# A change to a kernel

A Trainium2 kernel in raw Bass. Each change is traced through the code before it is run; then its result is given, and at the end why.

## The inputs

From the reference program:

~~~python
kernel_name = 'mk_decoder_postln_d1_seqx_r8_82f4a5'
~~~

The reference program's inputs, by name, type and shape:

~~~text
x: float32 [16, 64, 512]
ctx_4096: float32 [16, 64, 512]
pos_BxS2: int32 [16, 64]
mask_BxSxS2_ik0: int32 [16, 64, 64]
L0_attn_Wq: float32 [512, 512]
L0_attn_Wk: float32 [512, 128]
L0_attn_Wv: float32 [512, 128]
L0_attn_Wo: float32 [512, 512]
L0_xattn_Wq: float32 [512, 4096]
L0_xattn_Wk: float32 [512, 1024]
L0_xattn_Wv: float32 [512, 1024]
L0_xattn_Wo: float32 [4096, 512]
L0_ffn_weight: float32 [512, 512]
L0_ffn_bias: float32 [512]
L0_ffn_centroids: float32 [64, 512]
L0_ffn_assignments: int32 [512]
~~~

## The kernel

This version passes the check below. Parts that the changes do not touch are left out, as marked.

~~~python
from contextlib import ExitStack
import concourse.bass as bass
from concourse import mybir
F32 = mybir.dt.float32
F32R = mybir.dt.float32r
I32 = mybir.dt.int32
ALU = mybir.AluOpType
ACT = mybir.ActivationFunctionType
AX = mybir.AxisListType
P = 128
B, S, E = 16, 64, 512
T = B * S // P
EC = E // P
# ... lines 14 to 20 stand in the diff
NEG2 = -1e9 * D2 ** 0.5
UN = 4
U = G2 * UN
# ... lines 24 to 26 left out
def bcast(ap, axis, n):
    v = ap.unsqueeze(axis)
    shape = list(v.shape)
    shape[axis] = n
    return v.broadcast_to(shape)
def decoder_layer(nc, x, ctx_in, pos, mask, w1q, w1k, w1v, w1o, w2q, w2k, w2v, w2o,
                  fw, fbias, fcent, fassign, c_ident, c_causal, c_rope1, c_rope2, out):
    stack = ExitStack()
    with stack:
        def sb(name, n, dt=F32, p=P):
            return stack.enter_context(nc.sbuf_tensor(name, [p, n], dt))
        def sem(name):
            return stack.enter_context(nc.semaphore(name))
        arena_r = sb("arena_r", 8192 + 25088, F32R)
        arena_f = sb("arena_f", 5120 + 4096 + 1024 + 7680)
        ident = sb("ident", P)
        causal = sb("causal", S, I32)
# ... lines 44 to 47 left out
        class Carver:
            def __init__(self, arena, at):
                self.arena, self.at = arena, at
            def take(self, n):
                v = self.arena[:, self.at:self.at + n]
                self.at += n
                return v
        def parts(carver, n):
            return [carver.take(n), carver.take(n)]
        def cut(ap, **kw):
            names = list(kw)
            return ap.rearrange(f"p ({' '.join(names)}) -> p {' '.join(names)}", **kw)
        r = Carver(arena_r, 0)
        xT = [cut(v, c=EC, n=B * S) for v in parts(r, EC * B * S)]
        r1, r2, r3 = (Carver(arena_r, r.at) for _ in range(3))
        f = Carver(arena_f, 0)
        raw = f.take(5120)
        res = cut(f.take(T * E), t=T, n=E)
        cs = cut(f.take(T * P), t=T, n=P)
        f1, f2, f3 = (Carver(arena_f, f.at) for _ in range(3))
# ... lines 68 to 77 stand in the diff
        x_st = f1.take(E)
# ... lines 79 to 84 stand in the diff
        x1n = arena_f[:, 17408:17920]
        w1_raw = cut(raw[:, 0:EC * (E + 2 * KV1)], c=EC, n=E + 2 * KV1)
        w1out_raw = cut(raw[:, EC * (E + 2 * KV1):5120], c=HG, n=E)
        r3.at = r2.at
        w2q_s = [cut(v, c=EC, j=2, f=2, n=P) for v in parts(r2, EC * HG * D2)]
        w2kv_s = [cut(v, c=EC, n=2 * D2) for v in parts(r2, EC * 2 * D2)]
        w2o_s = [cut(v, h=HG, n=E) for v in parts(r2, HG * E)]
        cT = [cut(v, t=T, c=EC, n=P) for v in parts(r2, EC * B * S)]
        qT2 = [cut(v, j=2, b=4, h=2, q=S) for v in parts(r2, HG * 2 * P)]
        r2.take(4 * P)
        v2 = [[cut(v, i=2, n=D2) for v in parts(r2, 2 * D2)] for _ in range(2)]
        pT2 = [cut(v, i=2, n=2 * P) for v in parts(r2, 4 * P)]
        at2 = [cut(v, h=HG, n=2 * P) for v in parts(r2, HG * 2 * P)]
# ... lines 98 to 144 left out
        banks = [psum(f"bank{i}")[:] for i in range(4)]
# ... lines 146 to 154 left out
        d_ident, d_w1o, d_x, d_const, d_res = sem("d_ident"), sem("d_w1o"), sem("d_x"), sem("d_const"), sem("d_res")
# ... lines 156 to 161 left out
        s_w1h, s_w1l, s_init, s_dinit = sem("s_w1h"), sem("s_w1l"), sem("s_init"), sem("s_dinit")
        s_w1oh, s_w1ol = sem("s_w1oh"), sem("s_w1ol")
        s_gate = sem("s_gate")
        s_xT, s_xh, s_xl = sem("s_xT"), sem("s_xh"), sem("s_xl")
        s_q, s_kv = sem("s_q"), sem("s_kv")
# ... lines 167 to 173 stand in the diff
        s_pv, s_ah, s_al, s_wo = sem("s_pv"), sem("s_ah"), sem("s_al"), sem("s_wo")
        s_res, s_ln, s_lp, s_x1n = sem("s_res"), sem("s_ln"), sem("s_lp"), sem("s_x1n")
# ... lines 176 to 199 left out
        ACT_TILES = range(4)
        XB = (0, 1, 2, 3, 3, 4, 3, 4)
        KB = (6, 5, 5)
        DB = (0, 1, 0, 1, 3, 4, 2, 5)
        PASSES = ((0, 0), (0, 1), (1, 0))
        def is_unit(u):
            return u < U if isinstance(u, int) else True
        def starts_with(u):
            return isinstance(u, int) and u == 0
        def turns_ctx(u):
# ... lines 210 to 212 left out
        def is_first(t):
            return isinstance(t, int) and t == 0
# ... lines 215 to 222 left out
        def f32(ap):
            return ap.bitcast(F32)
# ... lines 225 to 241 left out
        def turn_of(g, c):
            j, ahead = (c + 1) % 2, c + 2 + c % 2
# ... lines 244 to 246 left out
        def _(sp):
# ... lines 248 to 253 left out
            sp.dma_start(ident[:], c_ident).then_inc(d_ident, 16)
            sp.dma_start(pos_i[:], pos).then_inc(d_pos, 16)
            for w, at in ((w1k, E), (w1v, E + KV1)):
                sp.dma_start(w1_raw[:, :, at:at + KV1], w.rearrange("(c p) n -> p c n", p=P)).then_inc(d_w1kv, 16)
            sp.dma_start(rope1[:], c_rope1).then_inc(d_const, 16)
            sp.dma_start(causal[:], c_causal).then_inc(d_const, 16)
            next_x(1)
            w1o_v = w1o.rearrange("(g h d) n -> g d h n", g=G1, h=HG)
            for g in range(G1):
                sp.dma_start(w1out_raw[D1 * g:D1 * g + D1, :, :], w1o_v[g]).then_inc(d_w1o, 16)
# ... lines 264 to 266 left out
            def stage_v(t, first):
# ... lines 268 to 270 left out
                for b in range(2):
                    for h in range(2):
# ... lines 273 to 279 stand in the diff
            load_mask(0)
            sp.wait_ge(r_table, 2)
            for table, half_ in ((cosT, 0), (sinT, S)):
                for h in range(2):
                    sp.dma_start(table[S * h:S * h + S, :], turned[half_:half_ + S, :]).then_inc(d_table, 16)
# ... lines 285 to 291 left out
            def load_q(g):
                sp.dma_start(w2q_raw, wq_v[:, :, bass.ds(g * HG * D2, HG * D2)]).then_inc(d_w2q, 16)
# ... lines 294 to 358 left out
            sp.wait_ge(s_w1l, EC + 1)
            sp.wait_ge(s_w1ol, HG)
# ... lines 361 to 384 left out
            sp.dma_start(bias_b, fbias.rearrange("(o n) -> o n", o=1).broadcast_to([P, E])).then_inc(d_bias, 16)
# ... lines 386 to 389 left out
            sp.dma_start(assign_i, fassign.rearrange("(o n) -> o n", o=1).broadcast_to([NC, E])).then_inc(d_assign, 16)
# ... lines 391 to 399 left out
        def _(pe):
# ... lines 401 to 406 left out
            TX, BQ, BKV, TR, SB, BO = banks[0], banks[1], banks[2], banks[3:5], banks[5:7], banks[7]
# ... lines 408 to 415 left out
            def b_stage(t, first):
                pe.wait_ge(s_xl, t + 1)
                for c in range(EC):
                    if first:
                        pe.wait_ge(s_w1l, c + 1)
                    for n, (a, b) in enumerate(PASSES):
                        mm = pe.matmul(BQ[:], xt[a][:, c, :], w1[b][:, c, 0:E], start=(c == 0 and n == 0),
                                       stop=(c == EC - 1 and n == 2))
                mm.then_inc(s_q, 1)
            def kv_stage(t, first):
                if first:
                    pe.wait_ge(s_w1l, EC + 1)
# ... lines 428 to 436 stand in the diff
                    mm = pe.transpose(TR[u % 2][:, i * P:(i + 1) * P], p1[u][:, i * P:(i + 1) * P], ident[:])
                mm.then_inc(s_pt, 1)
            def pv_stage(v, half_, first):
                if half_ == 0:
                    if first:
                        pe.wait_ge(r_table, 2)
# ... lines 443 to 449 stand in the diff
                            mm = pe.matmul(BO[:, 2 * P * b:2 * P * (b + 1)], vpad[a][:, b, j * P:(j + 1) * P],
                                           pT1[k][:, b, j, :, :].rearrange("p a n -> p (a n)"),
                                           start=(j == 0 and n == 0 and b == 0), stop=(j == 3 and n == 2),
# ... lines 453 to 476 stand in the diff
                    pe.wait_ge(s_w1ol, HG)
                product(out_bank(v)[:], lambda a, c: at1[a][:, c, :, :].rearrange("p b q -> p (b q)"),
# ... lines 479 to 496 stand in the diff
                if i is not None:
                    pe.wait_ge(s_rk, i + 1)
                    pe.wait_ge(s_vr, i + 1)
                for c in range(EC):
                    mm = pe.transpose(bank[:, c * P:(c + 1) * P], x1n[:, c * P:(c + 1) * P], ident[:])
# ... lines 502 to 508 stand in the diff
                    mm.then_inc(r_turn, 1)
            def first_steps():
                b_stage(0, True)
# ... lines 512 to 518 stand in the diff
                s_stage(i, (0, 1), not old)
                if not following:
                    pv_stage(v, 0, False)
                    pv_stage(v, 1, False)
                    x1_stage(w, i)
                    s_stage(i, (2, 3), False)
# ... lines 525 to 554 stand in the diff
                return product(BQ2[j][:, 2 * P * f:2 * P * (f + 1)], lambda a, e: w2q_s[a][:, e, j, f, :],
                               lambda b, e: xT[b][:, e, tok], EC)
# ... lines 557 to 560 left out
            def q_turn(k, j, cp, f, chunks=range(EC)):
                if chunks[0] == 0:
                    pe.wait_ge(c_rq, 2 * k + f - 1)
                tok = slice(4 * cp * P, 4 * cp * P + 4 * P)
                for e in chunks:
                    for n, (a, b) in enumerate(PASSES):
# ... lines 567 to 594 left out
            def pv(u, c, first):
# ... lines 596 to 600 left out
                for i in range(2):
                    bank = (BO2, BS2)[i]
                    pe.wait_ge(c_pl, 2 * u + i + 1)
                    for n, (a, b) in enumerate(PASSES):
                        for s in range(2):
                            rows = slice(S * s, S * s + S)
# ... lines 607 to 678 left out
            pe.wait_ge(d_ident, 16)
# ... lines 680 to 696 left out
            pe.wait_ge(s_cp, 4 * T)
# ... lines 698 to 720 left out
            pe.wait_ge(s_pl, 4 * T)
# ... lines 722 to 845 left out
            pe.wait_ge(s_dinit, 6)
# ... lines 847 to 861 left out
        def _(act):
            def copy(dst, src, done):
                act.activation(dst, src, ACT.Copy).then_inc(done, 1)
            def x_high(t):
                act.wait_ge(s_xT, t + 1)
                copy(xt[0], banks[1][:].rearrange("p (c n) -> p c n", c=EC), s_xh)
            for c in range(EC):
                act.dma_start(w1_raw[:, c, 0:E], w1q[c * P:(c + 1) * P, :]).then_inc(d_w1q[c], 16)
            x_high(0)
            for c in range(EC):
                act.wait_ge(d_w1q[c], 16)
                copy(w1[0][:, c, 0:E], w1_raw[:, c, 0:E], s_w1h)
            act.wait_ge(d_w1kv, 32)
            copy(w1[0][:, :, E:], w1_raw[:, :, E:], s_w1h)
            def w1out_high(h):
                act.wait_ge(d_w1o, 16 * G1)
                copy(w1out[0][:, h, :], w1out_raw[:, h, :], s_w1oh)
            def table_copy(n):
                act.wait_ge(r_turn, n + 1)
                copy(turned[:, 512 * n:512 * n + 512], banks[7 * n][:], r_table)
            def p_high(v, u, first):
# ... lines 883 to 889 stand in the diff
                if not first:
                    act.wait_ge(s_wo, v)
                copy(at1[0], banks[7][:].rearrange("p (b a q) -> p a b q", b=2, a=4), s_ah)
# ... lines 893 to 929 stand in the diff
                    act.wait_ge(s_pv, i)
                copy(v_blocks(vpad[0]), v_st, s_vh)
            def x1_keep(w):
# ... lines 933 to 947 stand in the diff
                    at_high(v, False)
                    expo(i, 0)
                    expo(i, 1)
# ... lines 951 to 987 stand in the diff
                copy(xT[0][:, :, bass.ds(w * P, P)], bank[:].rearrange("p (c n) -> p c n", c=EC), s_x1h)
            def wq_high(g, h):
                if isinstance(g, int) and g == 0:
                    act.wait_ge(d_w2q, 16)
                else:
                    act.wait_ge(d_w2half[h // 2], 16 * g)
                copy(head_of(w2q_s[0], h), raw_head(g, h), c_wqh)
            def wkv_high(g, i):
                act.wait_ge(d_w2kv, 32 * (g + 1))
                copy(w2kv_s[0][:, 2 * i:2 * i + 2, :], w2kv_raw[:, 2 * i:2 * i + 2, :], c_wkh)
            def wo_high(g, h):
                act.wait_ge(d_w2o, 16 * (g + 1))
                copy(w2o_s[0][:, h, :], w2o_raw[:, h, :], c_woh)
# ... lines 1001 to 1030 left out
            def slot(u, g, c):
# ... lines 1032 to 1039 left out
                if c == 0:
                    if starts_with(u):
                        act.wait_ge(s_wo, T)
# ... lines 1043 to 1181 left out
        def _(pool):
            pool.memset(f32(vpad[0]), 0.0).then_inc(s_init, 1)
            pool.memset(f32(vpad[1]), 0.0).then_inc(s_init, 1)
            pool.memset(half[:], -0.5).then_inc(s_init, 1)
            pool.memset(half8, -0.5).then_inc(s_dinit, 1)
# ... lines 1187 to 1200 stand in the diff
                if not first:
                    pool.wait_ge(s_pt, 4 * v + u - 3)
                pool.tensor_tensor(cut(p1[u], b=8, k=S), cut(sc1[u % 2], b=8, k=S), bcast(mx1[u], 2, S),
                                   ALU.subtract).then_inc(s_sub, 1)
            def norm(v, u):
                pool.wait_ge(s_rc, 4 * v + u + 1)
                pool.tensor_tensor(cut(p1[u], b=8, k=S), cut(p1[u], b=8, k=S), bcast(sm1[u], 2, S),
                                   ALU.mult).then_inc(s_pn, 1)
# ... lines 1209 to 1211 left out
            def query_sum(t):
                pool.wait_ge(s_rq, t + 1)
# ... lines 1214 to 1225 stand in the diff
                                   ALU.subtract).then_inc(s_vl, 1)
# ... lines 1227 to 1234 stand in the diff
                v, w = i - 1, i - 2
                sub(i, 0, not old)
                if not following:
                    wq_low(0, 2)
                sub(i, 1, not old)
                if not following:
# ... lines 1241 to 1243 left out
                    sub(i, 2, False)
                    norm(i, 1)
                    sub(i, 3, False)
# ... lines 1247 to 1259 stand in the diff
            def sum_first(u, j):
                pool.wait_ge(c_rq, 2 * u + j + 1)
                a, b = u1q_first, u2q_first
                pool.tensor_tensor(a[:, 0, j, :], a[:, 0, j, :], b[:, 1, j, :], ALU.subtract)
                pool.tensor_tensor(a[:, 1, j, :], a[:, 1, j, :], b[:, 0, j, :], ALU.add).then_inc(c_qs, 1)
            def sum_q(k):
                pool.wait_ge(c_rq, 2 * k + 2)
                pool.tensor_tensor(u1q[:, 0], u1q[:, 0], u2q[:, 1], ALU.subtract).then_inc(c_qs, 1)
                pool.tensor_tensor(u1q[:, 1], u1q[:, 1], u2q[:, 0], ALU.add).then_inc(c_qs, 1)
            def sum_k(u):
                pool.wait_ge(c_rk, u + 1)
                pool.tensor_tensor(u1k, u1k, u2k, ALU.add).then_inc(c_ks, 1)
            def wq_low(g, h):
                pool.wait_ge(c_wqh, 4 * g + h + 1)
                pool.tensor_tensor(head_of(w2q_s[1], h), raw_head(g, h), f32(head_of(w2q_s[0], h)),
                                   ALU.subtract).then_inc(c_wql, 1)
            def wkv_low(g, i):
                cs_ = slice(2 * i, 2 * i + 2)
                pool.wait_ge(c_wkh, 2 * g + i + 1)
                pool.tensor_tensor(w2kv_s[1][:, cs_, :], w2kv_raw[:, cs_, :], f32(w2kv_s[0][:, cs_, :]),
                                   ALU.subtract).then_inc(c_wkl, 1)
            def wo_low(g, h):
                pool.wait_ge(c_woh, 4 * g + h + 1)
                pool.tensor_tensor(w2o_s[1][:, h, :], w2o_raw[:, h, :], f32(w2o_s[0][:, h, :]),
                                   ALU.subtract).then_inc(c_wol, 1)
            def shift(u):
# ... lines 1286 to 1288 left out
                pool.tensor_tensor(cut(p2, b=8, k=S), cut(sc2, b=8, k=S), bcast(mx2, 2, S),
                                   ALU.subtract).then_inc(c_sub, 1)
            def normalise(u):
                pool.wait_ge(c_rc, u + 1)
                pool.tensor_tensor(cut(p2, b=8, k=S), cut(p2, b=8, k=S), bcast(sm2, 2, S),
                                   ALU.mult).then_inc(c_pn, 1)
# ... lines 1295 to 1363 left out
            pool.tensor_tensor(bias_s[S:P], bias_b[S:P], f32(bias_s[S:P]), ALU.subtract).then_inc(f_bl, 1)
# ... lines 1365 to 1372 left out
            def mean_pair(n):
                a, b = ACT_PAIRS[n]
                pool.wait_ge(h_s, b)
                pool.tensor_scalar(nmean[:, a:b], sums[:, a:b], -1.0 / E, None, ALU.mult).then_inc(h_m, 1)
            def root_pair(n):
                a, b = ACT_PAIRS[n]
                pool.wait_ge(h_q, b)
                pool.tensor_scalar(var8[:, a:b], var8[:, a:b], 1.0 / E, EPS, ALU.mult, ALU.add).then_inc(h_v, 1)
# ... lines 1381 to 1383 left out
                pool.tensor_tensor(nmean[:, a:b], nmean[:, a:b], rstd8[:, a:b], ALU.mult).then_inc(h_v, 1)
            def finish(t):
# ... lines 1386 to 1388 left out
                pool.tensor_scalar(nmean[:, t:t + 1], mv8[:, 2 * t:2 * t + 1], rstd8[:, t:t + 1], -1.0,
                                   ALU.mult, ALU.mult).then_inc(f_nm, 1)
# ... lines 1391 to 1399 left out
        def _(dve):
            def low(dst, src, high, done):
                dve.tensor_tensor(dst, src, f32(high), ALU.subtract).then_inc(done, 1)
            def hold():
                dve.sem_inc(s_gate, 1)
            def x_low(t):
                dve.wait_ge(s_xh, t + 1)
                low(xt[1], banks[1][:].rearrange("p (c n) -> p c n", c=EC), xt[0], s_xl)
            def rope_q(t, first):
                q = banks[1][:].rearrange("p (h d) -> p h d", h=H1)
# ... lines 1410 to 1416 stand in the diff
                dve.tensor_tensor(t2[:, :, 1:D1:2], q[:, :, 0:D1:2], sin, ALU.mult).then_inc(s_rq, 1)
            def rope_k(t, first):
                k = banks[2][:, 0:KV1].rearrange("p (h d) -> p h d", h=G1)
# ... lines 1420 to 1439 stand in the diff
            def residual(v):
                return res[:, bass.ds(v, 1), :].rearrange("p t n -> p (t n)")
            def add1(v):
                dve.wait_ge(s_wo, v + 1)
                dve.tensor_tensor(residual(v), out_bank(v)[:], residual(v), ALU.add).then_inc(s_res, 1)
            def stats1(w):
                dve.wait_ge(s_res, w + 1)
                hold()
                dve.bn_stats(st6, residual(w)).then_inc(s_ln, 1)
            def moments1(w):
                dve.wait_ge(s_ln, 3 * w + 1)
                hold()
                dve.bn_aggr(mv, st6).then_inc(s_ln, 1)
                dve.wait_ge(s_ln, 3 * w + 2)
                dve.tensor_scalar(mv[:, 1:2], mv[:, 1:2], EPS, None, ALU.add).then_inc(s_ln, 1)
            def norm1(w):
                dve.wait_ge(s_lp, w + 1)
                if not is_first(w):
                    dve.wait_ge(s_x1c, w)
                dve.tensor_scalar(x1n, residual(w), mv[:, 0:1], rstd, ALU.subtract, ALU.mult).then_inc(s_x1n, 1)
            def x1_low(w, bank=banks[2]):
# ... lines 1461 to 1539 stand in the diff
                low(w1[1][:, c, 0:E], w1_raw[:, c, 0:E], w1[0][:, c, 0:E], s_w1l)
# ... lines 1541 to 1547 stand in the diff
                low(cT[1][:, t, :, :], ctx_bank(t)[:].rearrange("p (c n) -> p c n", c=EC),
                    cT[0][:, t, :, :], c_xl)
            def rope_first(u, j):
# ... lines 1551 to 1554 left out
                tok = slice(2 * u * P, 2 * u * P + 2 * P)
                dve.tensor_tensor(u1q_first[:, :, j, :], q, bcast(cosT[:, tok], 1, 2), ALU.mult)
                dve.tensor_tensor(u2q_first[:, :, j, :], q, bcast(sinT[:, tok], 1, 2), ALU.mult).then_inc(c_rq, 1)
            def rope2_q(k, cp, f):
# ... lines 1559 to 1563 left out
                dve.tensor_tensor(u2q[:, f], banks[f][:], sinT[:, tok], ALU.mult).then_inc(c_rq, 1)
            def rope2_k(u, c, first):
# ... lines 1566 to 1569 left out
                t1, t2 = (w.rearrange("p (i f d) -> p i f d", i=2, f=2) for w in (u1k, u2k))
# ... lines 1571 to 1574 left out
                dve.tensor_tensor(t2[:, :, 1, :], k[:, :, 0, :], sin, ALU.mult).then_inc(c_rk, 1)
            def add_out(v, c, i):
                dve.wait_ge(c_wo, 2 * v + i + 1)
                y = res[:, 2 * c + i, :]
                dve.tensor_tensor(y, banks[6 + i][:], y, ALU.add).then_inc(c_acc, 1)
# ... lines 1580 to 1592 left out
            def aggregate(t, n):
# ... lines 1594 to 1597 left out
                dve.tensor_scalar(var8[:, t:t + 1], mv8[:, 2 * t + 1:2 * t + 2], EPS, None, ALU.add).then_inc(f_var, 1)
            def masked_max2(u, c):
                sc = cut(sc2, h=2, n=4 * S)
# ... lines 1601 to 1604 left out
                dve.copy_predicated(sc, bcast(mask_i[:, c * 4 * S:(c + 1) * 4 * S], 1, 2),
                                    bcast(neg2.broadcast_to([P, 4 * S]), 1, 2)).then_inc(c_cp, 1)
                dve.wait_ge(c_cp, u + 1)
                dve.tensor_reduce(mx2, cut(sc2, b=8, k=S), AX.X, ALU.max).then_inc(c_mx, 1)
            def total2(v):
                dve.wait_ge(c_ex, v + 1)
                dve.tensor_reduce(sm2, cut(p2, b=8, k=S), AX.X, ALU.add).then_inc(c_sum, 1)
# ... lines 1612 to 1671 left out
            def values_low(u, c):
                dve.wait_ge(c_vh, u + 1)
                low(v2[c % 2][1], banks[2][:].rearrange("p (i n) -> p i n", i=2)[:, :, D2:2 * D2], v2[c % 2][0], c_vl)
# ... lines 1675 to 1680 left out
            tile_steps(T - 2)
            tile_steps(T - 1)
# ... lines 1683 to 1689 stand in the diff
            p_low(v, 0)
            total(v, 3)
            p_low(v, 1)
            ctx_low(0)
            ctx_low(1)
            p_low(v, 2)
            p_low(v, 3)
            rope_first(0, 1)
            stats1(v - 1)
            moments1(v - 1)
            norm1(v - 1)
            at_low(v)
            rope2_k(0, 0, True)
            add1(v)
            stats1(v)
            dve.tensor_tensor(pair_sum[:], ident[:, 0:NC], ident[:, NC:P], ALU.add).then_inc(f_ps, 1)
            moments1(v)
            x1_low(v - 1, banks[7])
            norm1(v)
            values_low(0, 0)
# ... lines 1710 to 1716 stand in the diff
                slot(u, 0, u)
            with dve.Fori(1, G2 - 2) as g:
# ... lines 1719 to 1723 left out
            def norm_tile(t):
                dve.wait_ge(f_pow, t + 1)
                dve.tensor_scalar(res[:, t, :], res[:, t, :], mv8[:, 2 * t:2 * t + 1], rstd8[:, t:t + 1],
                                  ALU.subtract, ALU.mult).then_inc(f_xn, 1)
# ... lines 1728 to 1734 left out
            def dots_max(n):
# ... lines 1736 to 1739 left out
                dve.tensor_scalar(ndmax[:, a:b], ndmax[:, a:b], -INV_TEMPERATURE, None, ALU.mult).then_inc(f_mx, 1)
            def find_hits(n):
                a, b = GROUPS[n]
                dve.wait_ge(f_ex, n + 1)
                dve.scalar_tensor_tensor(hits[:, a:b, :], bcast(tot8[:, a:b], 2, NC), THRESHOLD, dots[:, a:b, :],
                                         ALU.mult, ALU.is_lt).then_inc(f_hot, 1)
# ... lines 1746 to 1754 left out
            def pick(t):
                dve.wait_ge(f_sel, 1 + sum(t >= b for _, b in GROUPS))
                dve.wait_ge(f_dense, t + 1)
                dve.scalar_tensor_tensor(picked[t], banks[DB[t]][:], qsel[:, t:t + 1], res[:, t, :],
                                         ALU.mult, ALU.add).then_inc(f_z, 1)
# ... lines 1760 to 1842 left out
            def choose(t):
# ... lines 1844 to 1846 left out
                dve.copy_predicated(res[:, t, :], row_i, picked[t]).then_inc(f_r, 1)
# ... lines 1848 to 1858 left out
            dve.tensor_scalar(res[:, T - 1, :], res[:, T - 1, :], mv8[:, 2 * T - 2:2 * T - 1], rstd8[:, T - 1:T],
                              ALU.subtract, ALU.mult).then_inc(f_xn, 1)
# ... lines 1861 to 1894 left out
        args.append(nc.dram_tensor(name, a.shape, _mybir.dt.from_np(a.dtype), kind="ExternalInput").ap())
# ... lines 1896 to 1899 left out
~~~

## The check

Each version is built for the chip and then run in the instruction-level simulator with its race detector on. The run must end, and the outputs must be finite and agree with the reference within bounds. A version can fail by a data race, a semaphore race, a deadlock, NaN or inf, wrong values, a read of memory that it has not written, or a refusal by the build. The simulator fills memory that was never written with NaN and refuses most reads of bytes that still belong to an earlier tile. The race detector takes semaphore waits and drains, with what follows from them, as order. Queue order serves between TensorE's matmuls and transposes, except in the row-tile case below; on another engine it does not order a compute instruction's write after an earlier compute instruction's read, whatever the distance. It also counts as data races, when nothing orders them, two engines on one PSUM bank and 32-partition quadrant, reads included; two matmuls from different row tiles of one tiling mode into one bank and quadrant; and two Pool instructions in which different Q7 cores both read or both write the same 16 partitions, the cores being counted from each operand's start partition. A wait on an engine's compute instruction covers its earlier compute instructions. Most reads of SBUF or PSUM bytes last written under another tensor's name are refused, padding included.

## Change 1, to the kernel above

~~~diff
--- before.py
+++ after.py
@@ -14,7 +14,7 @@
 H1, G1, D1 = 32, 8, 16
 KV1 = G1 * D1
 SCALE1 = 1.0 / D1 ** 0.5
-NEG1 = -1e38
+BAR = -2.0 ** 120
 H2, G2, D2 = 32, 8, 128
 HG = H2 // G2
 SCALE2 = 1.0 / D2 ** 0.5
@@ -68,10 +68,12 @@
         w1 = [cut(v, c=EC, n=E + 2 * KV1) for v in parts(r1, EC * (E + 2 * KV1))]
         w1out = [cut(v, c=HG, n=E) for v in parts(r1, HG * E)]
         xt = [cut(v, c=EC, n=P) for v in parts(r1, EC * P)]
-        stack_q = cut(r1.take(H1 * 64), h=H1, r=64)
-        stack_k = cut(r1.take(G1 * 128), g=G1, r=128)
-        qT1 = cut(r1.take(16 * P), b=2, j=16, q=S)
-        kT1 = cut(r1.take(G1 * P), g=G1, n=P)
+        choose = cut(r1.take(P), j=2, q=S)
+        bars = cut(r1.take(512), x=8, k=S)
+        r1.take(4 * 608)
+        qT1 = [cut(v, b=2, e=HG, q=S) for v in parts(r1, HG * P)]
+        kT1 = [cut(v, b=2, i=4, k=S) for v in parts(r1, 4 * P)]
+        r1.take(1024)
         vpad = [cut(v, b=2, n=640) for v in parts(r1, 2 * 640)]
         pT1 = [cut(v, b=2, j=4, a=2, n=P) for v in parts(r1, G1 * 2 * P)]
         at1 = [cut(v, a=4, b=2, q=S) for v in parts(r1, 4 * P)]
@@ -79,6 +81,8 @@
         t1q, t2q = f1.take(E), f1.take(E)
         t1k, t2k = f1.take(KV1), f1.take(KV1)
         v_raw = f1.take(KV1)
+        spread = f1.take(4 * 144)
+        spread_k = cut(spread, i=4, x=144)[:, :, 0:P].rearrange("p i (g r) -> p i g r", g=2)[:, :, :, 0:D1]
         v_st = cut(f1.take(2 * G1 * D1), b=2, j=4, x=2 * D1)
         sc1 = [f1.take(512), f1.take(512)]
         p1 = [f1.take(512) for _ in range(4)]
@@ -167,7 +171,7 @@
         s_rq, s_rk, s_qs, s_ks = sem("s_rq"), sem("s_rk"), sem("s_qs"), sem("s_ks")
         s_qh, s_ql, s_kh, s_kl = sem("s_qh"), sem("s_ql"), sem("s_kh"), sem("s_kl")
         s_vr, s_vh, s_vl = sem("s_vr"), sem("s_vh"), sem("s_vl")
-        s_qk, s_qke = sem("s_qk"), sem("s_qke")
+        s_qt, s_kt, s_bar = sem("s_qt"), sem("s_kt"), sem("s_bar")
         s_s, s_cp, s_mx, s_sub = sem("s_s"), sem("s_cp"), sem("s_mx"), sem("s_sub")
         s_ex, s_sum, s_rc, s_pn = sem("s_ex"), sem("s_sum"), sem("s_rc"), sem("s_pn")
         s_pt, s_ph, s_pl = sem("s_pt"), sem("s_ph"), sem("s_pl")
@@ -273,7 +277,7 @@
                         sp.dma_start(v_st[S * h:S * h + S, b, :, D1 * h:D1 * h + D1],
                                      v_raw[S * b:S * b + S].rearrange("p (j x) -> p j x", x=2 * D1)
                                      [:, :, D1 * h:D1 * h + D1]).then_inc(d_v, 16)
-            sp.wait_ge(s_dinit, 6)
+            sp.wait_ge(s_dinit, 4)
             stage_v(0, True)
             next_x(2)
             sp.dma_start(res, x.rearrange("(t p) n -> p t n", p=P)).then_inc(d_res, 16)
@@ -428,9 +432,7 @@
                 product(BKV[:, 0:2 * KV1], lambda a, c: xt[a][:, c, :],
                         lambda b, c: w1[b][:, c, E:E + 2 * KV1], EC).then_inc(s_kv, 1)
             def pt_stage(v, u):
-                if u < 2:
-                    pe.wait_ge(s_qke, 6 * v + 5 + u)
-                else:
+                if u >= 2 or not is_first(v):
                     pe.wait_ge(s_pl, 4 * v + u - 1)
                 pe.wait_ge(s_pn, 4 * v + u + 1)
                 for i in range(4):
@@ -443,7 +445,7 @@
                     pe.wait_ge(s_vl, v + 1)
                     if not first:
                         pe.wait_ge(s_res, v)
-                pe.wait_ge(s_pl, 4 * v + 2 * half_ + 2)
+                pe.wait_ge(s_pl, 4 * v + 3 + half_)
                 for j in range(2 * half_, 2 * half_ + 2):
                     for n, (a, k) in enumerate(PASSES):
                         for b in range(2):
@@ -453,24 +455,21 @@
                                            skip_group_check=True)
                 if half_ == 1:
                     mm.then_inc(s_pv, 1)
-            QK = (TX, TR[0], TR[1])
-            def qk_stage(t, first):
-                pe.wait_ge(s_ql, t + 1)
+            def q_turns(t):
+                pe.wait_ge(s_qs, t + 1)
+                if not is_first(t):
+                    pe.wait_ge(s_kl, t)
                 if isinstance(t, int) and t == 1:
                     pe.wait_ge(r_table, 1)
-                for j, (kind, n) in enumerate((("q", 0), ("q", 1), ("k", 0), ("q", 2), ("q", 3), ("k", 1))):
-                    if j == 2:
-                        pe.wait_ge(s_kl, t + 1)
-                    if j >= 3:
-                        pe.wait_ge(s_qke, 6 * t + j - 2)
-                    elif j > 0 and not first:
-                        pe.wait_ge(s_pl, 4 * t - 2 + j)
-                    for i in range(4):
-                        m = 4 * n + i
-                        src = f32(stack_q[:, 2 * m:2 * m + 2, :].rearrange("p h r -> p (h r)")) \
-                            if kind == "q" else f32(stack_k[:, m, :])
-                        mm = pe.transpose(QK[j % 3][:, i * P:(i + 1) * P], src, ident[:])
-                    mm.then_inc(s_qk, 1)
+                for e in range(HG):
+                    mm = pe.transpose(TX[:, e * P:(e + 1) * P], t1q.rearrange("p (g r) -> p g r", g=G1)[:, :, e * D1:(e + 1) * D1], ident[:])
+                mm.then_inc(s_qt, 1)
+            def k_turns(t):
+                pe.wait_ge(s_ks, t + 1)
+                pe.wait_ge(s_ql, t + 1)
+                for i in range(4):
+                    mm = pe.transpose(TX[:, i * P:(i + 1) * P], spread[:, i * P:(i + 1) * P], ident[:])
+                mm.then_inc(s_kt, 1)
             def wo_stage(v, t, first):
                 pe.wait_ge(s_al, v + 1)
                 if first:
@@ -479,18 +478,28 @@
                         lambda b, c: w1out[b][:, 2 * (c % 2) + c // 2, :], 4).then_inc(s_wo, 1)
             def s_stage(t, units, first):
                 even, odd = units
-                pe.wait_ge(s_qke, 6 * t + 3 + 3 * (even // 2))
+                heads = slice(even, even + 2)
                 if even >= 2 or not first:
                     pe.wait_ge(s_cp, 4 * t + odd - 1)
-                for i in range(4):
-                    g = 4 * (even // 2) + i
-                    for b in range(2):
+                else:
+                    pe.wait_ge(s_bar, 2)
+                for u in units:
+                    rows = slice(S * (u % 2), S * (u % 2) + S)
+                    pe.matmul(SB[u % 2], choose[rows].rearrange("p j q -> p (j q)"),
+                              bars[rows].rearrange("p x k -> p (x k)"), start=True, stop=False,
+                              skip_group_check=True)
+                if even == 0:
+                    pe.wait_ge(s_ql, t + 1)
+                    pe.wait_ge(s_kl, t + 1)
+                for b in range(2):
+                    for n, (a, c) in enumerate(PASSES):
                         for u in units:
                             rows = slice(S * (u % 2), S * (u % 2) + S)
-                            mm = pe.matmul(SB[u % 2][:, (4 * b + i) * S:(4 * b + i + 1) * S],
-                                           qT1[rows, b, 2 * g:2 * g + 2, :].rearrange("p j q -> p (j q)"),
-                                           kT1[rows, g, b * S:(b + 1) * S], start=True, stop=True)
-                            if i == 3 and b == 1:
+                            mm = pe.matmul(SB[u % 2][:, 4 * S * b:4 * S * b + 4 * S],
+                                           qT1[a][rows, b, heads, :].rearrange("p e q -> p (e q)"),
+                                           kT1[c][rows, b, :, :].rearrange("p i k -> p (i k)"),
+                                           start=False, stop=(n == 2), skip_group_check=True)
+                            if b == 1 and n == 2:
                                 mm.then_inc(s_s, 1)
             def x1_stage(w, i, bank=BKV):
                 pe.wait_ge(s_x1n, w + 1)
@@ -502,7 +511,7 @@
                 mm.then_inc(s_x1T, 1)
             def table_turn():
                 pe.wait_ge(d_cs, 16 * T)
-                pe.wait_ge(s_qke, 6)
+                pe.wait_ge(s_kl, 1)
                 for n in range(2):
                     for t in range(4):
                         mm = pe.transpose((TX, BO)[n][:, t * P:(t + 1) * P], cs[:, 4 * n + t, :], ident[:])
@@ -512,7 +521,8 @@
                 kv_stage(0, True)
                 pe.wait_ge(s_rq, 1)
                 a_stage(1)
-                qk_stage(0, True)
+                q_turns(0)
+                k_turns(0)
             def tile_steps(i):
                 following, ahead, old, oldest = tile_stages(i)
                 v, w = i - 1, i - 2
@@ -525,30 +535,31 @@
                     wo_stage(v, i, False)
                     return
                 b_stage(i + 1, False)
-                s_stage(i, (2, 3), not old)
                 if oldest:
                     x1_stage(w, i)
+                s_stage(i, (2, 3), not old)
                 if old:
                     pv_stage(v, 0, not oldest)
                     pv_stage(v, 1, not oldest)
                 else:
                     table_turn()
-                pt_stage(i, 0)
+                q_turns(i + 1)
                 if oldest:
                     pe.wait_ge(s_x1l, i - 1)
                 else:
                     pe.wait_ge(s_rk, i + 1)
                     pe.wait_ge(s_vr, i + 1)
                 kv_stage(i + 1, False)
-                pt_stage(i, 1)
+                pt_stage(i, 0)
                 if ahead:
                     pe.wait_ge(s_rq, i + 2)
                     a_stage(i + 2)
+                pt_stage(i, 1)
+                k_turns(i + 1)
                 if old:
                     wo_stage(v, i, not oldest)
                 pt_stage(i, 2)
                 pt_stage(i, 3)
-                qk_stage(i + 1, False)
             BQ2, BKV2, TR2, BS2, BO2 = banks[0:2], banks[2], banks[3], banks[4:6], banks[6:8]
             def q_proj(c, j, f):
                 tok = slice(2 * c * P, 2 * c * P + 2 * P)
@@ -883,7 +894,7 @@
                 act.wait_ge(s_pt, 4 * v + u + 1)
                 if u == 0 and not first:
                     act.wait_ge(s_pv, v)
-                copy(pT1[0][:, :, 2 * (u // 2):2 * (u // 2) + 2, u % 2, :],
+                copy(pT1[0][:, :, 2 * (u % 2):2 * (u % 2) + 2, u // 2, :],
                      banks[3 + u % 2][:].rearrange("p (b j n) -> p b j n", b=2, j=2), s_ph)
             def at_high(v, first):
                 act.wait_ge(s_pv, v + 1)
@@ -893,37 +904,26 @@
             def expo(v, u):
                 act.wait_ge(s_sub, 4 * v + u + 1)
                 act.activation(p1[u], p1[u], ACT.Exp, scale=SCALE1).then_inc(s_ex, 1)
-            def first_high(t):
-                act.wait_ge(s_qs, t + 1)
+            def q_high(t):
+                act.wait_ge(s_qt, t + 1)
                 if not is_first(t):
-                    act.wait_ge(s_qk, 6 * t)
-                copy(stack_q.rearrange("p h (a b d) -> p h a b d", a=2, b=2)[:, :, 0],
-                     bcast(t1q.rearrange("p (h d) -> p h d", h=H1), 2, 2), s_qh)
+                    act.wait_ge(s_s, 4 * t)
+                copy(qT1[0].rearrange("p b e q -> p e b q"),
+                     banks[0][:].rearrange("p (e b q) -> p e b q", e=HG, b=2), s_qh)
             def key_high(t):
-                act.wait_ge(s_ks, t + 1)
-                copy(stack_k.rearrange("p g (a b d) -> p g a b d", a=4, b=2)[:, :, :, 0],
-                     bcast(t1k.rearrange("p (g d) -> p g d", g=G1), 2, 4), s_kh)
+                act.wait_ge(s_kt, t + 1)
+                copy(kT1[0].rearrange("p b i k -> p i b k"),
+                     banks[0][:].rearrange("p (i b k) -> p i b k", i=4, b=2), s_kh)
+            def scores_copy1(v, u, first):
+                act.wait_ge(s_s, 4 * v + u + 1)
+                if u >= 2 or not first:
+                    act.wait_ge(s_sub, 4 * v + u - 1)
+                copy(sc1[u % 2], banks[5 + u % 2][:], s_cp)
             def value_raw(t):
                 act.wait_ge(s_rk, t + 1)
                 if not is_first(t):
                     act.wait_ge(s_vl, t)
                 copy(v_raw, banks[2][:, KV1:2 * KV1], s_vr)
-            def turned_copies(t):
-                n_q = n_k = 0
-                if not is_first(t):
-                    act.wait_ge(s_s, 4 * t)
-                for j, kind in enumerate("qqkqqk"):
-                    act.wait_ge(s_qk, 6 * t + j + 1)
-                    if j == 3 and is_first(t):
-                        x_high(1)
-                    src = banks[(0, 3, 4)[j % 3]][:].rearrange("p (g n) -> p g n", g=4)
-                    if kind == "q":
-                        copy(qT1[:, :, 4 * n_q:4 * n_q + 4, :].rearrange("p b j q -> p j b q"),
-                             src.rearrange("p g (b q) -> p g b q", b=2), s_qke)
-                        n_q += 1
-                    else:
-                        copy(kT1[:, 4 * n_k:4 * n_k + 4, :], src, s_qke)
-                        n_k += 1
             def value_high(i):
                 act.wait_ge(d_v, 64 * (i + 1))
                 if not is_first(i):
@@ -933,15 +933,17 @@
                 act.wait_ge(s_x1n, w + 1)
                 copy(res[:, bass.ds(w, 1), :].rearrange("p t n -> p (t n)"), x1n, s_x1c)
             def first_steps():
-                first_high(0)
+                x_high(1)
+                q_high(0)
                 key_high(0)
                 value_raw(0)
                 for h in range(HG):
                     w1out_high(h)
-                turned_copies(0)
             def tile_steps(i):
                 following, ahead, old, oldest = tile_stages(i)
                 v, w = i - 1, i - 2
+                scores_copy1(i, 0, not old)
+                scores_copy1(i, 1, not old)
                 if not following:
                     wq_high(0, 2)
                     wq_high(0, 3)
@@ -951,37 +953,40 @@
                     value_high(i)
                     x1_keep(w)
                     x1_high(w)
+                    scores_copy1(i, 2, False)
+                    scores_copy1(i, 3, False)
                     wkv_high(0, 0)
                     wkv_high(0, 1)
                     expo(i, 2)
                     expo(i, 3)
                     return
-                expo(i, 0)
                 if oldest:
                     x1_high(w)
+                expo(i, 0)
+                scores_copy1(i, 2, not old)
+                if oldest:
+                    x1_keep(w)
                 expo(i, 1)
-                first_high(i + 1)
+                scores_copy1(i, 3, not old)
                 if old:
                     at_high(v, not oldest)
                 else:
                     table_copy(0)
                     table_copy(1)
+                expo(i, 2)
+                q_high(i + 1)
                 p_high(i, 0, not old)
-                expo(i, 2)
                 p_high(i, 1, not old)
+                value_high(i)
                 expo(i, 3)
+                key_high(i + 1)
                 if ahead:
                     x_high(i + 2)
-                key_high(i + 1)
-                value_high(i)
-                if oldest:
-                    x1_keep(w)
+                else:
+                    wq_high(0, 0)
+                    wq_high(0, 1)
                 p_high(i, 2, not old)
                 p_high(i, 3, not old)
-                if not ahead:
-                    wq_high(0, 0)
-                    wq_high(0, 1)
-                turned_copies(i + 1)
                 value_raw(i + 1)
             def x1_high(w, bank=banks[2]):
                 act.wait_ge(s_x1T, w + 1)
@@ -1187,14 +1192,13 @@
             pool.memset(f32(ones[:]), 1.0).then_inc(s_dinit, 1)
             pool.memset(f32(share[:]), 2.0 / P).then_inc(s_dinit, 1)
             pool.memset(v_st, 0.0).then_inc(s_dinit, 1)
-            for i in range(2):
-                pool.memset(sc1[i], NEG1).then_inc(s_dinit, 1)
+            pool.memset(spread, 0.0).then_inc(s_dinit, 1)
             pool.memset(neg2, NEG2).then_inc(s_dinit, 1)
             def gather_rope(t):
                 pool.indirect_dma_start(cs[:, t, :], None, c_rope2,
                                         bass.IndirectOffsetOnAxis(ap=pos_i[:, t:t + 1], axis=0)).then_inc(d_cs, 16)
             pool.wait_ge(d_pos, 16)
-            for t in range(T - 3):
+            for t in range(T - 4):
                 gather_rope(t)
             def sub(v, u, first):
                 pool.wait_ge(s_mx, 4 * v + u + 1)
@@ -1214,12 +1218,12 @@
                 pool.tensor_tensor(t1q, t1q, t2q, ALU.add).then_inc(s_qs, 1)
             def key_sum(t):
                 pool.wait_ge(s_rk, t + 1)
-                pool.tensor_tensor(t1k, t1k, t2k, ALU.add).then_inc(s_ks, 1)
-            def key_low(t):
-                pool.wait_ge(s_kh, t + 1)
-                sk = stack_k.rearrange("p g (a b d) -> p g a b d", a=4, b=2)
-                pool.tensor_tensor(sk[:, :, :, 1], bcast(t1k.rearrange("p (g d) -> p g d", g=G1), 2, 4),
-                                   f32(sk[:, :, :, 0]), ALU.subtract).then_inc(s_kl, 1)
+                if is_first(t):
+                    pool.wait_ge(s_dinit, 5)
+                else:
+                    pool.wait_ge(s_kt, t)
+                t1, t2 = (w.rearrange("p (g i d) -> p i g d", g=2, i=4) for w in (t1k, t2k))
+                pool.tensor_tensor(spread_k, t1, t2, ALU.add).then_inc(s_ks, 1)
             def value_low(i):
                 pool.wait_ge(s_vh, i + 1)
                 pool.tensor_tensor(v_blocks(vpad[1]), v_st, f32(v_blocks(vpad[0])),
@@ -1227,8 +1231,7 @@
             def first_steps():
                 query_sum(0)
                 key_sum(0)
-                key_low(0)
-                for t in range(T - 3, T):
+                for t in range(T - 4, T):
                     gather_rope(t)
             def tile_steps(i):
                 following, ahead, old, oldest = tile_stages(i)
@@ -1247,13 +1250,12 @@
                     return
                 query_sum(i + 1)
                 norm(i, 0)
+                sub(i, 2, not old)
                 norm(i, 1)
-                sub(i, 2, not old)
+                key_sum(i + 1)
                 sub(i, 3, not old)
                 norm(i, 2)
-                key_sum(i + 1)
                 norm(i, 3)
-                key_low(i + 1)
                 value_low(i)
                 if old:
                     root1(v)
@@ -1410,7 +1412,7 @@
                 t1, t2 = (v.rearrange("p (h d) -> p h d", h=H1) for v in (t1q, t2q))
                 dve.wait_ge(s_q, t + 1)
                 if not first:
-                    dve.wait_ge(s_ql, t)
+                    dve.wait_ge(s_qt, t)
                 dve.tensor_tensor(t1, q, bcast(rope1[:, 0:D1], 1, H1), ALU.mult)
                 sin = bcast(rope1[:, D1:D1 + 8], 1, H1)
                 dve.scalar_tensor_tensor(t2[:, :, 0:D1:2], q[:, :, 1:D1:2], -1.0, sin, ALU.mult, ALU.mult)
@@ -1420,20 +1422,26 @@
                 t1, t2 = (v.rearrange("p (h d) -> p h d", h=G1) for v in (t1k, t2k))
                 dve.wait_ge(s_kv, t + 1)
                 if not first:
-                    dve.wait_ge(s_kl, t)
+                    dve.wait_ge(s_ks, t)
                 dve.tensor_tensor(t1, k, bcast(rope1[:, 0:D1], 1, G1), ALU.mult)
                 sin = bcast(rope1[:, D1:D1 + 8], 1, G1)
                 dve.scalar_tensor_tensor(t2[:, :, 0:D1:2], k[:, :, 1:D1:2], -1.0, sin, ALU.mult, ALU.mult)
                 dve.tensor_tensor(t2[:, :, 1:D1:2], k[:, :, 0:D1:2], sin, ALU.mult).then_inc(s_rk, 1)
             def p_low(v, u):
                 dve.wait_ge(s_ph, 4 * v + u + 1)
-                js = slice(2 * (u // 2), 2 * (u // 2) + 2)
-                low(pT1[1][:, :, js, u % 2, :], banks[3 + u % 2][:].rearrange("p (b j n) -> p b j n", b=2, j=2),
-                    pT1[0][:, :, js, u % 2, :], s_pl)
+                js = slice(2 * (u % 2), 2 * (u % 2) + 2)
+                low(pT1[1][:, :, js, u // 2, :], banks[3 + u % 2][:].rearrange("p (b j n) -> p b j n", b=2, j=2),
+                    pT1[0][:, :, js, u // 2, :], s_pl)
             def q_low(t):
                 dve.wait_ge(s_qh, t + 1)
-                sq = stack_q.rearrange("p h (a b d) -> p h a b d", a=2, b=2)
-                low(sq[:, :, 1], bcast(t1q.rearrange("p (h d) -> p h d", h=H1), 2, 2), sq[:, :, 0], s_ql)
+                low(qT1[1].rearrange("p b e q -> p e b q"),
+                    banks[0][:].rearrange("p (e b q) -> p e b q", e=HG, b=2),
+                    qT1[0].rearrange("p b e q -> p e b q"), s_ql)
+            def k_low(t):
+                dve.wait_ge(s_kh, t + 1)
+                low(kT1[1].rearrange("p b i k -> p i b k"),
+                    banks[0][:].rearrange("p (i b k) -> p i b k", i=4, b=2),
+                    kT1[0].rearrange("p b i k -> p i b k"), s_kl)
             def at_low(v):
                 dve.wait_ge(s_ah, v + 1)
                 low(at1[1], banks[7][:].rearrange("p (b a q) -> p a b q", b=2, a=4), at1[0], s_al)
@@ -1461,79 +1469,75 @@
                 dve.wait_ge(s_x1h, w + 1)
                 low(xT[1][:, :, bass.ds(w * P, P)], bank[:].rearrange("p (c n) -> p c n", c=EC),
                     xT[0][:, :, bass.ds(w * P, P)], s_x1l)
-            def masked(v, u, first):
-                dve.wait_ge(s_s, 4 * v + u + 1)
-                if u >= 2 or not first:
-                    dve.wait_ge(s_sub, 4 * v + u - 1)
-                sc = cut(sc1[u % 2], b=8, k=S)
-                hold()
-                dve.copy_predicated(sc, bcast(causal[:], 1, 8), cut(banks[5 + u % 2][:], b=8, k=S)).then_inc(s_cp, 1)
             def largest(v, u):
                 dve.wait_ge(s_cp, 4 * v + u + 1)
                 dve.tensor_reduce(mx1[u], cut(sc1[u % 2], b=8, k=S), AX.X, ALU.max).then_inc(s_mx, 1)
-            def masked_max(v, u, first):
-                masked(v, u, first)
-                largest(v, u)
             def total(v, u):
                 dve.wait_ge(s_ex, 4 * v + u + 1)
                 dve.tensor_reduce(sm1[u], cut(p1[u], b=8, k=S), AX.X, ALU.add).then_inc(s_sum, 1)
                 dve.wait_ge(s_sum, 4 * v + u + 1)
                 dve.reciprocal(sm1[u], sm1[u]).then_inc(s_rc, 1)
+            def causal_bars():
+                dve.wait_ge(d_ident, 16)
+                dve.tensor_tensor(choose, bcast(ident[:, 0:S], 1, 2), bcast(ident[:, S:P], 1, 2),
+                                  ALU.add).then_inc(s_bar, 1)
+                dve.tensor_scalar(bars, bcast(causal[:], 1, 8), -BAR, BAR, ALU.mult, ALU.add).then_inc(s_bar, 1)
             def first_steps():
                 rope_q(0, True)
                 rope_k(0, True)
+                x_low(1)
+                causal_bars()
                 q_low(0)
+                k_low(0)
                 for h in range(HG):
                     dve.wait_ge(s_w1oh, h + 1)
                     low(w1out[1][:, h, :], w1out_raw[:, h, :], w1out[0][:, h, :], s_w1ol)
-                x_low(1)
             def tile_steps(i):
                 following, ahead, old, oldest = tile_stages(i)
                 v, w = i - 1, i - 2
                 if not following:
                     wq_low(0, 0)
                     wq_low(0, 1)
-                    masked_max(i, 0, False)
+                    largest(i, 0)
                     norm1(w)
-                    masked_max(i, 1, False)
+                    largest(i, 1)
                     at_low(v)
                     total(i, 0)
-                    masked_max(i, 2, False)
+                    largest(i, 2)
                     total(i, 1)
                     x1_low(w)
                     add1(v)
-                    masked_max(i, 3, False)
+                    largest(i, 3)
                     return
-                masked(i, 0, not old)
-                masked(i, 1, not old)
                 largest(i, 0)
                 largest(i, 1)
                 rope_q(i + 1, False)
-                masked(i, 2, not old)
                 total(i, 0)
-                total(i, 1)
+                largest(i, 2)
                 if oldest:
                     x1_low(w)
-                largest(i, 2)
-                masked_max(i, 3, not old)
+                largest(i, 3)
+                total(i, 1)
                 if old:
                     at_low(v)
+                rope_k(i + 1, False)
+                q_low(i + 1)
+                p_low(i, 0)
                 total(i, 2)
-                rope_k(i + 1, False)
                 total(i, 3)
-                p_low(i, 0)
                 p_low(i, 1)
-                q_low(i + 1)
+                k_low(i + 1)
+                if old:
+                    add1(v)
+                if ahead:
+                    x_low(i + 2)
+                if old:
+                    stats1(v)
+                    moments1(v)
                 p_low(i, 2)
                 p_low(i, 3)
-                if old:
-                    add1(v)
-                    stats1(v)
-                    moments1(v)
-                if ahead:
-                    x_low(i + 2)
-                    if old:
-                        norm1(v)
+                if ahead and old:
+                    norm1(v)
             x_low(0)
             for c in range(EC):
                 dve.wait_ge(s_w1h, c + 1)
@@ -1541,7 +1545,7 @@
             dve.wait_ge(s_w1h, EC + 1)
             low(w1[1][:, :, E:], w1_raw[:, :, E:], w1[0][:, :, E:], s_w1l)
             dve.wait_ge(d_const, 32)
-            dve.wait_ge(s_dinit, 6)
+            dve.wait_ge(s_dinit, 5)
             dve.wait_ge(s_init, 3)
             def ctx_low(t):
                 dve.wait_ge(c_xh, t + 1)
@@ -1683,7 +1687,7 @@
             v = T - 1
             dve.wait_ge(d_cs, 16 * T)
             total(v, 2)
-            dve.wait_ge(s_kl, T)
+            dve.wait_ge(s_kt, T)
             dve.wait_ge(s_vl, T)
             dve.wait_ge(d_table, 64)
             rope_first(0, 0)
@@ -1710,7 +1714,7 @@
             rope_first(1, 0)
             rope_first(1, 1)
             dve.wait_ge(d_mask, 32)
-            dve.wait_ge(s_dinit, 7)
+            dve.wait_ge(s_dinit, 6)
             dve.tensor_scalar(mask_i[:], mask_i[:], 0, None, ALU.is_equal).then_inc(c_mask, 1)
             x1_low(v, banks[7])
             for u in range(UN):
~~~

### Trace

1. The hunks in order.
 - Constant `NEG1` goes and `BAR` comes.
 - r1 carve: `choose`, `bars` and a gap replace `stack_q`/`stack_k`, and `qT1`/`kT1` become high/low pairs.
 - f1 carve: `spread` (576 words) is added.
 - Semaphores `s_qt`, `s_kt`, `s_bar` replace `s_qk`, `s_qke`.
 - `s_dinit` thresholds change on SP (6 to 4) and DVE (6 to 5, 7 to 6).
 - PE: `pt_stage` and `pv_stage` waits, `q_turns`/`k_turns` through bank 0, `s_stage` with a bar matmul plus three passes, `table_turn` wait, new tile order.
 - ACT: `p_high` indices, `q_high`, `key_high`, `scores_copy1`, new order.
 - Pool: memset of `spread`, 4 late gathers instead of 3, `key_sum` writes `spread_k`.
 - DVE: waits in `rope_q`/`rope_k`, `p_low`, `q_low`, `k_low`, removal of `masked`, new `causal_bars`, new order, tail wait `s_kt, T`.

2. r1 space. Old: 2048 + 1024 + 2048 + 1024 = 6144 words. New: 128 + 512 + 2432 + 1024 + 1024 + 1024 = 6144. Everything behind keeps its place. The r1 total is 6144 + 4096 + 1024 + 6144 + 2560 + 4096 + 1024 = 25088, exactly the arena's share.

3. f1 space. 512 + 1024 + 256 + 128 + 576 + 256 + 1024 + 2048 = 5824 words, starting at 10240, ends at 16064, below `x1n` at 17408. The f2 tiles that share these words are left out, so overlap in the hand-over to the second layer cannot be formed.

4. Does the K layout meet the Q layout? `q_turns` takes `r = e*16..e*16+15` of each of 8 groups, so partition 16g + d holds q. `spread_k` puts group 4g'+i at column 144i + 64g' + d. `k_turns` reads columns 128i to 128i+127, so that data lands on partition 16i + 64g' + d = 16(4g'+i) + d. For i = 3, g' = 1 the columns are 496 to 511, inside the read ending at 512. The layouts agree, and the zeros elsewhere come from the `spread` memset, which `key_sum` awaits with `s_dinit, 5`.

5. Are the `s_dinit` counts right? `half8`, `ones`, `share`, `v_st` give 4, `spread` 5, `neg2` 6. SP needs `v_st`: 4. DVE needs `neg2` later: 6. PE's unchanged wait for 6 can be met. Each count fits.

6. Bars as numbers: `causal * 2^120 - 2^120` is 0 where causal is 1 and -2^120 where it is 0. `choose` row k is `ident[k, q] + ident[k, 64+q]`, one at q = k mod 64 and repeated for j = 0, 1. The matmul over 64 rows therefore puts row q of the bars under both heads, [128, 512], one bank. The bar matmul has `start=True` and covers the whole bank; the six score matmuls per unit have `start=False`, so they add, which matches the Trainium skill's PSUM page on `first_mm`. Units 0 and 1 use different row tiles but different banks. Numerically this holds.

7. Bank 0 hand-over for tile 0: `q_turns` -> `s_qt` 1 -> `q_high` -> `s_qh` 1 -> `q_low` -> `s_ql` 1 -> `k_turns` -> `s_kt` 1 -> `key_high` -> `k_low` -> `s_kl` 1 -> `table_turn`, which waits `s_kl, 1`. For tile 1, `q_turns(1)` waits `s_kl, 1` and `r_table, 1`. No two engines meet on that bank here.

8. The new name `choose` needs its writer and readers resolved. It is bound in `decoder_layer`: `choose = cut(r1.take(P), j=2, q=S)`. PE reads `choose[rows]` inside `s_stage`; no printed line under `def _(pe):` rebinds it, so PE finds the AP.

9. The DVE writer is `causal_bars`, nested in `def _(dve):`, with `dve.tensor_tensor(choose, bcast(ident[:, 0:S], 1, 2), ...)`. Which `choose` is that? The same DVE body holds, at twelve spaces of indent and untouched by the diff, `def choose(t):`, whose body ends in `dve.copy_predicated(res[:, t, :], row_i, picked[t]).then_inc(f_r, 1)`. A `def` is an assignment in its enclosing function, so `choose` is a local of `_(dve)` for the whole of that body, and it hides the outer AP in every nested function, `causal_bars` among them.

10. Could the call come where the outer AP is still visible? Python decides scope for the whole function body, so position does not restore the outer name. `causal_bars()` runs from DVE's `first_steps()`. Its call line is left out, but tile 0 has to be prepared before `tile_steps(T - 2)`, long before `def choose(t):` executes. At that time the cell is empty and the lookup raises NameError ("free variable ... referenced before assignment"). Were the call to come after the `def`, the operand would be a Python function instead of an access pattern, which is no legal destination either. Both branches stop while instructions are being built.

11. Could a left-out line separate the scopes? Printed lines before and after `def choose(t):` share the same indent and the handle `dve`, and `res`, `mv8` and `rstd8` are used on both sides, consistent with one body. Nothing printed opens another block between `def _(dve):` and it. The name `bars` has no such twin among the printed lines.

12. Remaining places in brief. `p_high` and `p_low` both moved to `u % 2` for j and `u // 2` for a, and agree. `pv_stage` half 0 needs u = 0 and 2, waiting for `s_pl` 4v+3; half 1 needs 1 and 3, waiting for 4v+4. `scores_copy1` writes `sc1[u % 2]` after `s_sub` 4v+u-1, the release of unit u-2. `s_stage` waits `s_cp` 4t+odd-1, the copies of both earlier units of the pair. `rope_k` waits `s_ks, t`, the sum that read `t1k`/`t2k`. None of these gives an earlier failure.

13. Weighing: arithmetic, layouts and the checked waits look sound, but the name clash in step 9 is met during construction on every run, before any simulated race or value could appear. The forecast is a build that stops with a name error at `causal_bars`. The residual doubt is only a left-out block boundary between the two places.

Verdict before the run: the build refuses it (chance of passing: 4 in 100).

### Result

The version was refused by the build.

~~~text
AssertionError: matmul: the stationary operand (lhsT) lowers to [[17920, 128], [64, 8], [1, 16]], which must be a [K, M] pattern with exactly one free dimension (got 3 dims including the partition dim); slice or rearrange lhsT so its free dims merge (the compiler back end: "RHS AP can only have one free dimension")
  line 403, in decoder_layer: @block.tensor
  line 694, in _: first_steps()
  line 524, in first_steps: q_turns(0)
  line 465, in q_turns: mm = pe.transpose(TX[:, e * P:(e + 1) * P], t1q.rearrange("p (g r) -> p g r", g=G1)[:, :, e * D1:(e + 1) * D1], ident[:])
~~~

## Trying a fix

The message refuses the stationary operand of `q_turns(0)`. In `[[17920, 128], [64, 8], [1, 16]]`, 17920 is the row of `arena_f` (5120 + 4096 + 1024 + 7680) and 128 the partitions; then come 8 groups 64 words apart and `D1` = 16 words each. They cannot merge, since 64 is not 16. The change's slice of `t1q` by `e` sets it off. A repair must make the free dims of each stationary operand merge, as one run of 128 columns for each `e` does. Rope uses one table for all heads and `query_sum` is elementwise, so permuting the q columns while splitting `w1_raw` suffices, without space or semaphores. The other new stationary operands merge. Step 9's clash over `choose` lies behind this fault, as the tensor block was built first; the AP needs another name.

~~~diff
--- before.py
+++ after.py
@@ -69,5 +69,5 @@
         w1out = [cut(v, c=HG, n=E) for v in parts(r1, HG * E)]
         xt = [cut(v, c=EC, n=P) for v in parts(r1, EC * P)]
-        choose = cut(r1.take(P), j=2, q=S)
+        chooser = cut(r1.take(P), j=2, q=S)
         bars = cut(r1.take(512), x=8, k=S)
         r1.take(4 * 608)
@@ -463,5 +463,5 @@
                     pe.wait_ge(r_table, 1)
                 for e in range(HG):
-                    mm = pe.transpose(TX[:, e * P:(e + 1) * P], t1q.rearrange("p (g r) -> p g r", g=G1)[:, :, e * D1:(e + 1) * D1], ident[:])
+                    mm = pe.transpose(TX[:, e * P:(e + 1) * P], t1q[:, e * P:(e + 1) * P], ident[:])
                 mm.then_inc(s_qt, 1)
             def k_turns(t):
@@ -486,5 +486,5 @@
                 for u in units:
                     rows = slice(S * (u % 2), S * (u % 2) + S)
-                    pe.matmul(SB[u % 2], choose[rows].rearrange("p j q -> p (j q)"),
+                    pe.matmul(SB[u % 2], chooser[rows].rearrange("p j q -> p (j q)"),
                               bars[rows].rearrange("p x k -> p (x k)"), start=True, stop=False,
                               skip_group_check=True)
@@ -882,5 +882,6 @@
             for c in range(EC):
                 act.wait_ge(d_w1q[c], 16)
-                copy(w1[0][:, c, 0:E], w1_raw[:, c, 0:E], s_w1h)
+                copy(cut(w1[0][:, c, 0:E], e=HG, g=G1, d=D1),
+                     w1_raw[:, c, 0:E].rearrange("p (g e d) -> p e g d", g=G1, e=HG), s_w1h)
             act.wait_ge(d_w1kv, 32)
             copy(w1[0][:, :, E:], w1_raw[:, :, E:], s_w1h)
@@ -1480,5 +1481,5 @@
             def causal_bars():
                 dve.wait_ge(d_ident, 16)
-                dve.tensor_tensor(choose, bcast(ident[:, 0:S], 1, 2), bcast(ident[:, S:P], 1, 2),
+                dve.tensor_tensor(chooser, bcast(ident[:, 0:S], 1, 2), bcast(ident[:, S:P], 1, 2),
                                   ALU.add).then_inc(s_bar, 1)
                 dve.tensor_scalar(bars, bcast(causal[:], 1, 8), -BAR, BAR, ALU.mult, ALU.add).then_inc(s_bar, 1)
@@ -1542,5 +1543,7 @@
             for c in range(EC):
                 dve.wait_ge(s_w1h, c + 1)
-                low(w1[1][:, c, 0:E], w1_raw[:, c, 0:E], w1[0][:, c, 0:E], s_w1l)
+                low(cut(w1[1][:, c, 0:E], e=HG, g=G1, d=D1),
+                    w1_raw[:, c, 0:E].rearrange("p (g e d) -> p e g d", g=G1, e=HG),
+                    cut(w1[0][:, c, 0:E], e=HG, g=G1, d=D1), s_w1l)
             dve.wait_ge(s_w1h, EC + 1)
             low(w1[1][:, :, E:], w1_raw[:, :, E:], w1[0][:, :, E:], s_w1l)
~~~

Both halves of `w1` now hold q columns in e, g, d order, so bank 1 and `t1q` do too. The slice for `e` is contiguous and still puts group g, element d on partition 16g + d, matching the keys. The new views have three free dims, as other copies here do, and no count or space total moves. The renamed AP resolves in both blocks. What remains is a further fault of the large reordering, such as a left-out use of shared space. Chance of passing: 77 in 100.

The patched version gave wrong values.

~~~text
output 0 (16, 64, 512): relative error 1.298e-01 (under 2e-2 is asked for); farthest at (9, 5, 146): 0.14676059782505035 for 1.215654969215393
~~~

### A second try, on top of the first

The build error and the name clash are gone; the wrong values are a further fault that they hid. Before change 1 the two partition halves held even and odd heads, `p_high` wrote `a = u % 2`, and block c = 2a + e' of `at1` held head 2e' + a of each group, which `2 * (c % 2) + c // 2` in `wo_stage` undoes. The change puts groups on the halves: `s_stage` takes heads `even` and `even + 1`, and `p_high` writes `a = u // 2`. The head is now 2a + e' = c. The change left the old index in place, so blocks 1 and 2 meet each other's `w1out` rows, giving the finite error 1.298e-01. The repair must index `w1out` by c. Permuting `at1` instead would touch both its writers.

~~~diff
--- before.py
+++ after.py
@@ -476,5 +476,5 @@
                     pe.wait_ge(s_w1ol, HG)
                 product(out_bank(v)[:], lambda a, c: at1[a][:, c, :, :].rearrange("p b q -> p (b q)"),
-                        lambda b, c: w1out[b][:, 2 * (c % 2) + c // 2, :], 4).then_inc(s_wo, 1)
+                        lambda b, c: w1out[b][:, c, :], 4).then_inc(s_wo, 1)
             def s_stage(t, units, first):
                 even, odd = units
~~~

The path from `qT1` through `pT1`, bank 7 and `at1` keeps head c in block c, and `w1o_v` loads head c of every group into block c of `w1out`, so each product meets its own rows. PE already waits for all four low parts, so the index needs no new wait. The last run ended with finite values and no race report; only a second numeric slip in left-out lines remains as a risk. Chance of passing: 94 in 100.

The patched version passed the check.

The last two runs differ only in the index of `w1out`, so they bear out the value fault by itself. The q columns split into `w1` in e, g, d order, with the contiguous slice in `q_turns`, and the renamed AP went in together and were not run apart. The patched version was not run on a chip. The patch cures the faults, adds no wait and keeps the whole change. Having `rope_q` write `t1q` and `t2q` in e, g, d order might serve instead; that was not run.

That the name clash alone stops the build stays untested: no run held it once PE was built.

## Why change 1 failed

The deciding rule, exactly one free dimension for `lhsT`, comes from the message. Before the change each query transpose read two neighbouring 64-word heads, `stack_q[:, 2 * m:2 * m + 2, :]`, which merge into one run.

The value fault has its own rule: block c of `at1` has to meet the `w1out` rows of the same head. The old index was right while `a = u % 2` named the head's parity; with `a = u // 2` it pairs 1 with 2.

On a chip. The build refuses this version, so no program exists and nothing reaches a chip.

The trace in hindsight. Right outcome, wrong cause. Steps 9 and 10 decided it, on `choose` hidden by `def choose(t):` in the DVE body. The clash is supported by the code and the patched version renames the AP to `chooser`, but the clash was not run by itself: PE was built first and stopped.

Step 4 traced which columns `q_turns` reads without testing the pattern as an operand.

Step 13 is false in "met during construction on every run" and in its forecast of a name error at `causal_bars`: the stop is the assertion in `q_turns(0)`. Its "arithmetic, layouts and the checked waits look sound" is also false: `lhsT` has two free dims, and the `w1out` index swaps heads 1 and 2, as the first try's wrong values bear out. Step 12 compared the new j and a of `p_high` and `p_low` with each other, but did not follow a into `wo_stage`.

Step 10 placed the left-out call by inference. The doubt on f2 overlap in step 3 is answered by the patched version, which keeps the same f1 carve and passes.

To carry over. When a change feeds a strided slice straight to a TensorE transpose or matmul, lower the stationary operand to [step, count] pairs and check that its free dims merge into one. When a head order changes, recheck the index of the weights that consume it.
